# A change to a kernel

A Trainium2 kernel in raw Bass. Each change is traced through the code before it is run; then its result is given, and at the end why.

## The inputs

The reference program's inputs, by name, type and shape:

~~~text
x: float32 [4, 1024, 256]
ctx_768: float32 [4, 64, 192]
L0_xattn_Wq1: float32 [256, 1024]
L0_xattn_Wk1: float32 [256, 1024]
L0_xattn_Wv1: float32 [256, 1024]
L0_xattn_Wo1: float32 [1024, 256]
L0_xattn_bo1: float32 [256]
L0_xattn_Wq2: float32 [256, 1024]
L0_xattn_Wk2: float32 [192, 1024]
L0_xattn_Wv2: float32 [192, 1024]
L0_xattn_Wo2: float32 [1024, 256]
L0_xattn_bo2: float32 [256]
L0_xattn_Wp: float32 [256, 2048]
L0_xattn_bp: float32 [2048]
L0_xattn_W2: float32 [1024, 256]
L0_xattn_b2: float32 [256]
L0_xattn_g1: float32 [256]
L0_xattn_be1: float32 [256]
L0_xattn_g2: float32 [256]
L0_xattn_be2: float32 [256]
L0_xattn_g3: float32 [256]
L0_xattn_be3: float32 [256]
~~~

## The kernel

This version passes the check below. Parts that the changes do not touch are left out, as marked.

~~~python
from collections import namedtuple
from contextlib import ExitStack
import concourse.bass as bass
from concourse import mybir
from concourse.alu_op_type import AluOpType as ALU
F32 = mybir.dt.float32
F32R = mybir.dt.float32r
ACT = mybir.ActivationFunctionType
AX = mybir.AxisListType
PART = 128
BANK = 512
EPS = 1e-5
SEMAPHORES = """
    x_loaded0 x_loaded1 cols_loaded ctx_loaded wkv2_loaded0 wkv2_loaded1 wkv2_loaded2 wkv2_loaded3 wqk_loaded wv_loaded wq2_loaded wo2_loaded
    wo1_loaded rows_loaded bp_loaded keys2_stored values2_stored keys2_loaded values2_loaded wp_loaded w2_loaded
    xf_loaded0 xf_loaded1 xf_loaded2 xf_loaded3 x1_stored x2_stored y_stored
    const mask_made padded wqk_split wv_split ffn_split probs_added bias_added bias3_added scaled2 keys2_lo
# ... lines 18 to 24 stand in the diff
Semaphores = namedtuple("Semaphores", SEMAPHORES.split())
class Waits:
    def __init__(self, engine):
        self.engine, self.seen = engine, {}
    def wait_ge(self, semaphore, value):
        if self.seen.get(semaphore.name, 0) < value:
            self.engine.wait_ge(semaphore, value)
            self.seen[semaphore.name] = value
def numbered(keys):
    return {key: i + 1 for i, key in enumerate(keys)}
def block_kernel(nc, x, ctx, Wq1, Wk1, Wv1, Wo1, bo1, Wq2, Wk2, Wv2, Wo2, bo2, Wp, bp, W2, b2,
                 g1, be1, g2, be2, g3, be3, out):
    B, N, DIM = x.shape
# ... lines 38 to 45 left out
    KT = DIM // PART
    PAIRS = HEADS // 2
    TILES = N // PART
    CHUNKS = N // BANK
    TPC = BANK // PART
# ... lines 51 to 53 left out
    GROUPS_B = PAIRS // 4
    GROUPS = B * GROUPS_B
    BC = PAIRS * CHUNKS
    NC = B * BC
    PRING = PAIRS + 1
    ARING = 3
    NT = B * TILES
    ROUNDS = NC * TILES
    TERMS = ((0, 0), (0, 1), (1, 0))
    FIRST = ((0, 0),)
    stack = ExitStack()
    with stack:
# ... lines 66 to 69 left out
        def overlay(*specs):
            with ExitStack() as scope:
                return [scope.enter_context(nc.sbuf_tensor(n, [PART, *shape], dt)) for n, shape, dt in specs]
# ... lines 73 to 77 left out
        rows = sb("rows", [PART, 3, DIM])
        xres = sb("xres", [PART, 2, TILES, DIM])
        hT = sb("hT", [PART, 2, KT, N], F32R)
        xn = sb("xn", [PART, TPC, DIM])
# ... lines 82 to 94 left out
        (oT, pT, vT, acc, qk1, sums, qk0, shift, maxima, raw_qk, wqk, raw_v, wv, wo1) = overlay(
            ("oT", [PRING, N], F32),
            ("pT", [TILES, 2, BANK], F32),
            ("vT", [TILES, BANK], F32),
            ("acc", [ARING, 2, BANK], F32),
            ("qk1", [4, N], F32R),
            ("sums", [2, BANK], F32),
            ("qk0", [4, N], F32R),
            ("shift", [BANK], F32R),
            ("maxima", [PART], F32),
            ("raw_qk", [2, KT, PART], F32),
# ... lines 106 to 113 stand in the diff
            ("wq2T", [PAIRS, DIM], F32),
            ("oT_last", [N], F32),
            ("keys2", [B, KT, INNER], F32),
            ("kv2", [2, PAIRS, B * M], F32),
            ("wo2", [PAIRS, DIM], F32),
            ("ctx_sb", [2, CD], F32),
            ("ctxT", [2, B, M], F32))
        (values2,) = overlay(("values2", [B // 2, PAIRS, 2, DIM], F32))
        QF = 2 * FF // 4
        (wp0, wp1, wp2, wp3, _, crossB, valuesB_lo, turned_lo0, turned_lo1, w2, _, turned_lo2, _, valuesA, valuesA_lo, _,
         crossA, probs0, probs1, probs2, nmax2, lsum2, rsum2, _, turned0, turned1, turned2, valuesB) = overlay(
            *((f"wp{q}", [2, KT, 2, QF // 2], F32R) for q in range(4)),
            ("oT_rest", [N], F32),
            ("crossB", [2, KT, INNER], F32R),
            ("valuesB_lo", [PAIRS, DIM], F32R),
            *((f"turned_lo{n}", [PAIRS, PART], F32R) for n in range(2)),
            ("w2", [2, FT, DIM], F32R),
            ("acc_kept", [N], F32),
            ("turned_lo2", [PAIRS, PART], F32R),
            ("acc_rest", [N], F32),
            ("valuesA", [PAIRS, DIM], F32R),
            ("valuesA_lo", [PAIRS, DIM], F32R),
            ("sums_kept", [N], F32),
            ("crossA", [2, KT, INNER], F32R),
            *((f"probs{n}", [N], F32) for n in range(3)),
# ... lines 139 to 141 left out
            ("valuesB", [PAIRS, DIM], F32R))
        wp = (wp0, wp1, wp2, wp3)
        (wp0_in, wp1_in, wp2_in, wp3_in, _, w2_in) = overlay(
            *((f"wp{q}_in", [2, KT, 2, QF // 2], F32) for q in range(4)), ("before_w2", [9 * N], F32),
            ("w2_in", [2, FT, DIM], F32))
# ... lines 147 to 150 left out
        (_, uT0, _, uT1, _, gate, _, u_full) = overlay(
            ("wp_kept", [9 * N], F32),
            ("uT0", [2, FT, BANK], F32R),
            ("w2_kept", [7 * N], F32),
            ("uT1", [2, FT, BANK], F32R),
            ("crossA_kept", [N], F32),
            ("gate", [4, BANK], F32),
            ("probs_kept", [N + PART], F32),
            ("u_full", [3, BANK], F32))
        uT = (uT0, uT1)
        xf = xres[:, :, :, :].rearrange("p a (c t) n -> p (a c) t n", t=TPC)
        SC = [ps(f"score{i}", [PART, 2 * BANK]) for i in range(2)]
        FS = ps("first_score", [PART, 2 * BANK])
# ... lines 164 to 169 stand in the diff
        x2_dram = nc.dram_tensor("x_middle2", (NCH // 2, PART, TPC, DIM), F32, kind="Internal").ap()
        s = Semaphores(*(stack.enter_context(nc.semaphore(name)) for name in Semaphores._fields))
# ... lines 172 to 179 left out
        turn_of = {key: i for i, key in enumerate(TURNS)}
# ... lines 181 to 206 left out
        def weights_of(P):
            c = (P % PAIRS) * PART
            return slice(c, c + PART)
        CTX_BANKS = ("S0a", "S0b", "S1a", "S1b", "PV", "PJ")
        WQ2_BANKS = ("PV", "PJ", "S0a", "S0b")
        def fold_banks(n):
            return CTX_BANKS[2 * n % 6], CTX_BANKS[2 * n % 6 + 1]
        PASS_BANKS = (("T0", "T1"), ("PV", "PJ"))
# ... lines 215 to 220 left out
        def slot(C):
            P, c = divmod(C, CHUNKS)
            (b, n), D = divmod(C, BC), C // (4 * CHUNKS)
            jobs = [("max", C + 1, "T1")] if C + 1 < NC else []
# ... lines 225 to 232 stand in the diff
            jobs += [(*job, through[i % len(through)]) for i, job in enumerate(between)]
# ... lines 234 to 240 stand in the diff
            return jt
        @block.tensor
        def _(e):
            need = Waits(e)
            free = dict.fromkeys(banks, ((s.const, 0),))
            def bank_free(*names):
                for name in names:
                    for semaphore, value in free[name]:
                        need.wait_ge(semaphore, value)
            def turn_half(key, k, bank):
                need.wait_ge(*rows_there(key))
                need.wait_ge(s.const, 2)
                bank_free(bank)
# ... lines 254 to 257 left out
                free[bank] = ((s.hT_lo, turned_by(key, k)),)
            def turn_norm(key, through=("T0", "T1")):
                for k, bank in enumerate(through):
# ... lines 261 to 264 left out
            def context_turn():
                for a in range(2):
                    for k, rows_k in ((0, PART), (1, CREST)):
# ... lines 268 to 270 left out
                        bank_free(bank)
                        e.transpose(banks[bank][0:rows_k, 0:PART], ctx_sb[:, a, k * PART:k * PART + rows_k],
                                    ident[:, :]).then_inc(s.ctx_turned, 1)
                        free[bank] = ((s.ctx_copied, 2 * a + k + 1),)
# ... lines 275 to 298 left out
            def fold_keys(p):
# ... lines 300 to 309 left out
                for semaphore, bank in zip((s.keys2_v, s.keys2_a), fold_banks(p)):
                    free[bank] = ((semaphore, p + 1),)
# ... lines 312 to 325 left out
            def project_qk(P, u, bank="PJ"):
                kind, c = (1 if u < 2 else 0), u % 2
# ... lines 328 to 337 left out
            def project_v(D, jt, bank="PJ"):
                need.wait_ge(s.wv_split, 2 * (D + 1))
# ... lines 340 to 345 left out
                last.then_inc(s.v_projected, 1)
# ... lines 347 to 366 left out
            def score(R, part, head):
                C, jt = R // TILES, R % TILES
# ... lines 369 to 379 left out
                else:
# ... lines 381 to 383 left out
                    free[f"S{R % 2}" + "ab"[head]] = ((s.exponential, R + 1),)
            def attend(R):
                C, jt = R // TILES, R % TILES
                D, p = C // (4 * CHUNKS), C // CHUNKS % 4
                need.wait_ge(s.v_copied, TILES * D + jt + 1)
                need.wait_ge(s.exponential, R + 1)
                bank = "S0a" if C + 1 < NC else "PV"
                if jt == 0:
                    bank_free(bank)
                for head in range(2):
                    c0 = p * PART + head * DH
                    last = e.matmul(banks[bank][head * DH:(head + 1) * DH, :], vT[:, v_slot(D, jt), c0:c0 + DH],
                                    pT[:, jt, head, :], start=(jt == 0), stop=(jt == TILES - 1))
                last.then_inc(s.attended, 1)
                if jt == TILES - 1:
                    free[bank] = ((s.oT_written, C + 1),)
            def sum_keys(C, bank="PJ"):
                need.wait_ge(s.probs_added, (TILES - 1) * (C + 1))
                need.wait_ge(s.const, 5)
                bank_free(bank)
                for head in range(2):
                    last = e.matmul(banks[bank][head * DH:(head + 1) * DH, :], ones[:, :], acc[:, C % ARING, head, :],
                                    start=True, stop=True)
                last.then_inc(s.summed, 1)
                free[bank] = ((s.sum_copied, C + 1),)
            def sum_two(C, bank):
                need.wait_ge(s.probs_added, (TILES - 1) * (C + 2))
                need.wait_ge(s.const, 5)
                bank_free(bank)
                for o in range(2):
                    for head in range(2):
                        g = 2 * o + head
                        last = e.matmul(banks[bank][g * DH // 2:(g + 1) * DH // 2, :], ones[:, 0:DH // 2],
# ... lines 417 to 429 stand in the diff
                for job in jobs:
                    if job[0] == "qk":
# ... lines 432 to 436 left out
                    elif job[0] == "out1":
                        out1(*job[1:])
                    else:
                        turn_half(*job[1:])
            def score2(i):
                j, half_n = i // TILES, i // TPC % 2
                for half in range(2):
# ... lines 444 to 450 left out
                    bank_free(bank)
                    for n, (h, w) in enumerate(TERMS):
                        for k in range(KT):
                            last = e.matmul(banks[bank], hT[:, h, k, i % TILES * PART:(i % TILES + 1) * PART],
                                            keys_hl[j % 2][:, w, k, half * BANK:(half + 1) * BANK],
                                            start=(n == k == 0), stop=(n == 2 and k == KT - 1))
                    last.then_inc(s.scored2, 1)
                free[f"S{i % 2}a"] = ((s.exp2_first, i + 1),)
                free[f"S{i % 2}b"] = ((s.soft_sub, i + 1),)
            def turn2(i):
                for half in range(2):
                    bank = f"T{half}"
                    need.wait_ge(s.scaled2, i + 1)
                    bank_free(bank)
# ... lines 465 to 470 left out
            def out2(i):
# ... lines 472 to 475 left out
                for n, (w, v) in enumerate(TERMS):
                    if w:
                        need.wait_ge(s.p2T_v, 2 * i + 2)
# ... lines 479 to 499 left out
            def ffn_down(c, j):
                bank = ("PV", "PJ")[j % 2]
                need.wait_ge(s.u_hi, FT * (c + 1))
                need.wait_ge(s.u_lo, FT * (c + 1))
# ... lines 504 to 530 left out
            for C in range(NC):
                for jt in range(TILES):
                    for part in range(len(TERMS) + 1):
                        for head in range(2):
                            score(TILES * C + jt, part, head)
                    if C + 1 < NC:
                        for head in range(2):
                            first_score(*next_part(C + 1, jt), head)
# ... lines 539 to 542 left out
                for jt in range(TILES):
                    attend(TILES * C + jt)
                whole_array(slot(C))
            for i in range(NT + 3):
# ... lines 547 to 551 left out
                    score2(i)
                if i % TPC in (2, 3) and i // TPC + 1 < NCH:
                    turn_half((2, i // TPC + 1), i % TPC - 2, ("PJ", "PV")[i % 2])
# ... lines 555 to 561 stand in the diff
                    turn_norm((3, 0), ("S0a", "S0b"))
            for c in range(NCH + 1):
                for f in range(FT):
# ... lines 565 to 571 left out
        def _(e):
# ... lines 573 to 588 left out
            def ln_rows(key, root, src, mv, rs, slots=range(TPC)):
                need.wait_ge(s.ln_rstd, root)
                need.wait_ge(s.ln_turned, KT * turn_of[key])
                for j in slots:
                    e.tensor_scalar(xn[:, j, :], src(j), mv[:, j, 0:1], rs[:, j:j + 1],
                                    ALU.subtract, ALU.mult).then_inc(s.ln_rows, 1)
# ... lines 595 to 606 left out
            def turn_half(key, k, bank):
                hi, lo = (hT[:, w, k, key[1] % 2 * BANK:(key[1] % 2 + 1) * BANK] for w in range(2))
# ... lines 609 to 617 left out
                e.tensor_tensor(lo, banks[bank], hi.bitcast(F32), ALU.subtract).then_inc(s.hT_lo, 1)
# ... lines 619 to 640 left out
            def split_qk(P, u, bank="PJ"):
                kind, c = (1 if u < 2 else 0), u % 2
                span = slice(c * BANK, (c + 1) * BANK)
                need.wait_ge(s.split_hi, qk_of[P, u])
                hi, lo = (qk[P % 2][:, 2 * kind + w, span] for w in range(2))
                e.scalar_tensor_tensor(lo, banks[bank], SCALE if kind == 0 else 1.0, hi.bitcast(F32),
                                       ALU.mult, ALU.subtract).then_inc(s.split_lo, 1)
# ... lines 648 to 663 left out
                                banks[bank][:, 0:PART].unsqueeze(1).to_broadcast([PART, TPC, PART]),
                                mask[:, :].unsqueeze(2).to_broadcast([PART, TPC, PART]), ALU.mult).then_inc(s.shift_in, 1)
            def invert_sums(C, halves=(0, 1)):
# ... lines 667 to 672 stand in the diff
                e.tensor_tensor(xres[:, b % 2, t, :], banks[bank][:, 0:DIM], xres[:, b % 2, t, :], ALU.add
                                ).then_inc(s.x1_added, 1)
                need.wait_ge(s.x1_added, TILES * b + t + 1)
                ln_stats(xres[:, b % 2, t, :], mv2[:, TILES * b + t, :], (2, TILES * b + t))
            def whole_array(jobs):
                for job in jobs:
                    if job[0] == "qk":
                        split_qk(*job[1:])
                    elif job[0] == "out1":
                        out1(*job[1:])
# ... lines 683 to 686 left out
            def split_keys(k, half):
                hi, lo = (keys_hl[0][:, w, k, half * BANK:(half + 1) * BANK] for w in range(2))
                need.wait_ge(s.keys2_hi, k + 1)
                last = e.tensor_tensor(lo, lo.bitcast(F32), hi.bitcast(F32), ALU.subtract)
                if half:
                    last.then_inc(s.keys2_lo_v, 1)
            def soften2(i):
                P3 = probs[i % 3][:, :].rearrange("p (h m) -> p h m", h=HEADS)
                need.wait_ge(s.exp2, i + 1)
                e.tensor_reduce(lsum2[:, i % 2, HA:], P3[:, HA:], AX.X, ALU.add).then_inc(s.soft_sum, 1)
                need.wait_ge(s.soft_sum, i + 1)
                need.wait_ge(s.scaled2, max(i - 1, 0))
                e.reciprocal(rsum2[:, i % 2, :], lsum2[:, i % 2, :]).then_inc(s.soft_inverse, 1)
            def exponential2(i):
# ... lines 701 to 704 left out
                if i >= 2:
                    need.wait_ge(s.exp2, i - 1)
                    need.wait_ge(s.soft_sub, i - 1)
                e.tensor_reduce(nm, s3, AX.X, ALU.max, negate=True).then_inc(s.soft_max, 1)
                if i % TPC in (2, 3) and i // TPC + 1 < NCH:
                    turn_half((2, i // TPC + 1), i % TPC - 2, ("PJ", "PV")[i % 2])
                need.wait_ge(s.soft_max, i + 1)
                need.wait_ge(s.turned2, 2 * (i - 2) if i >= 3 else 0)
                need.wait_ge(s.max_turned, NC)
                e.tensor_tensor(P3[:, HB:], s3[:, HB:], nm[:, HB:].unsqueeze(2).to_broadcast([PART, HB, M]), ALU.add
                                ).then_inc(s.soft_sub, 1)
            def turn2(i):
                need.wait_ge(s.attended, ROUNDS)
                need.wait_ge(s.summed, summed_by(NC - 1))
                need.wait_ge(s.out2_product, max(i - 2, 0))
                for half in range(2):
                    hi, lo = (part[:, 4 * half:4 * half + 4, :].rearrange("p j n -> p (j n)") for part in turned[i % 3])
                    need.wait_ge(s.p2T_a, 2 * i + half + 1)
                    e.tensor_tensor(lo, banks[f"T{half}"], hi.bitcast(F32), ALU.subtract).then_inc(s.p2T_v, 1)
            def out2(i):
# ... lines 725 to 727 left out
                e.tensor_tensor(rows_of, banks[("PJ", "PV")[i % 2]][:, 0:DIM], rows_of, ALU.add
                                ).then_inc(s.x2_added, 1)
                need.wait_ge(s.x2_added, i + 1)
                ln_stats(rows_of, mv3[:, i, :], (3, i))
            def ffn_up(c, f):
# ... lines 733 to 736 left out
                need.wait_ge(s.u_lo, i - 2 if i >= 3 else 0)
                e.scalar_tensor_tensor(u_full[:, i % 3, :], banks[("S0b", "S1b")[f % 2]], bp_col[:, f:f + 1],
                                       gate[:, i % 4, :], ALU.add, ALU.mult).then_inc(s.gated, 1)
                need.wait_ge(s.u_hi, i + 1)
                need.wait_ge(s.gated, i + 1)
                need.wait_ge(s.down_product, TPC * (c - 1) if c >= 2 else 0)
                e.tensor_tensor(uT[c % 2][:, 1, f, :], u_full[:, i % 3, :], uT[c % 2][:, 0, f, :].bitcast(F32),
                                ALU.subtract).then_inc(s.u_lo, 1)
            def ffn_down(c, j):
                need.wait_ge(s.down_product, TPC * c + j + 1)
                need.wait_ge(s.bias3_added, c + 1)
                e.tensor_tensor(xf[:, c % 4, j, :], banks[("PV", "PJ")[j % 2]][:, 0:DIM], xf[:, c % 4, j, :],
                                ALU.add).then_inc(s.y_added, 1)
# ... lines 750 to 772 left out
            for C in range(NC):
                b, n = divmod(C, BC)
# ... lines 775 to 777 left out
                            row_max(*next_part(C + 1, i), head)
                    gather_max(C + 1)
                if C == NC - 1:
# ... lines 781 to 786 stand in the diff
                    stats1(b + 1, 2 * (n - 5))
                    stats1(b + 1, 2 * (n - 5) + 1)
                if n == BC - 6:
# ... lines 790 to 799 left out
            for i in range(NT + 3):
# ... lines 801 to 810 left out
                if i < TILES:
                    out1(B - 1, i, last_out1(i))
# ... lines 813 to 838 left out
        def _(e):
# ... lines 840 to 864 left out
            def hT_free(key):
                norm, i = key
                if norm == 1 and i >= CHUNKS:
                    b = i // CHUNKS
                    need.wait_ge(s.qk_projected, qk_of[PAIRS * b - 1, 2 + i % CHUNKS])
                    need.wait_ge(s.v_projected, GROUPS_B * TILES * b)
                elif norm == 2 and i < CHUNKS:
                    need.wait_ge(s.qk_projected, qk_of[PAIRS * B - 1, 2 + i])
                    need.wait_ge(s.v_projected, GROUPS * TILES)
# ... lines 874 to 893 left out
            def context_product(n):
                need.wait_ge(s.ctx_product, n + 1)
                e.copy(kv2[:, n // PAIRS, n % PAIRS, :], banks[CTX_BANKS[n % 6]][:, 0:B * M]).then_inc(s.kv2_a, 1)
# ... lines 897 to 907 left out
            def fold_values(n):
                half, b2 = divmod(n, B // 2)
                need.wait_ge(s.values2_product, n + 1)
                need.wait_ge(s.keys2_product, PAIRS)
                for head, bank in enumerate(fold_banks(n % 2)):
                    e.copy(values2[:, b2, 2 * half:2 * half + 2, head, :],
                           banks[bank].rearrange("p (o n) -> p o n", o=2)).then_inc(s.values2_a, 1)
            def split_qk(P, u, bank="PJ"):
                kind, c = (1 if u < 2 else 0), u % 2
# ... lines 917 to 919 left out
                e.activation(qk[P % 2][:, 2 * kind, c * BANK:(c + 1) * BANK], banks[bank], ACT.Copy,
                             scale=SCALE if kind == 0 else 1.0).then_inc(s.split_hi, 1)
            def copy_v(D, jt, bank="PJ"):
                n = TILES * D + jt
                need.wait_ge(s.v_projected, n + 1)
                need.wait_ge(s.values2_product, PAIRS // 2 * (B // 2))
                if D:
                    need.wait_ge(s.attended, (4 * CHUNKS * D - 1) * TILES + jt + 1)
                e.copy(vT[:, v_slot(D, jt), :], banks[bank]).then_inc(s.v_copied, 1)
            def exponential(R):
                jt = R % TILES
                need.wait_ge(s.scored, 2 * R + 2)
                need.wait_ge(s.keys2_stored, 16)
                if R >= TILES:
                    need.wait_ge(s.attended, R - TILES + 1)
                    need.wait_ge(s.probs_added, (TILES - 1) * (R // TILES - 1) + max(jt, 1))
                e.activation(pT[:, jt].rearrange("p h n -> p (h n)"), SC[R % 2][:, :], ACT.Exp
                             ).then_inc(s.exponential, 1)
            def write_oT(C):
                P, c = C // CHUNKS, C % CHUNKS
                need.wait_ge(s.attended, TILES * (C + 1))
                need.wait_ge(s.values2_stored, 16)
                if P >= PRING:
# ... lines 943 to 948 stand in the diff
                e.copy(sums[:, C % 2, :], banks[bank]).then_inc(s.sum_copied, 1)
            def copy_two(C, bank):
                need.wait_ge(s.summed, summed_by(C))
                for o in range(2):
                    need.wait_ge(s.oT_scaled, max(C + o - 1, 0))
                    for r in range(4):
                        g = 2 * o + r // 2
                        last = e.copy(sums[r * DH // 2:(r + 1) * DH // 2, o, :],
                                      banks[bank][g * DH // 2:(g + 1) * DH // 2, :])
                    last.then_inc(s.sum_copied, 1)
            def whole_array(jobs):
                for job in jobs:
# ... lines 961 to 966 left out
            def split_keys(j, k):
                hi, lo = (keys_hl[j % 2][:, w, k, :] for w in range(2))
                need.wait_ge(s.keys2_loaded, 16 * (j + 1))
                e.copy(hi, lo.bitcast(F32)).then_inc(s.keys2_hi, 1)
            def split_values(j, half):
                hi, lo = (part[:, 4 * half:4 * half + 4, :] for part in values[j % 2])
                need.wait_ge(s.values2_loaded, 32 * (j + 1))
                if j == 1:
                    need.wait_ge(s.out1_product, NT)
                e.copy(hi, lo.bitcast(F32)).then_inc(s.values2_hi, 1)
            def exponential2(i):
# ... lines 978 to 980 left out
                need.wait_ge(s.soft_max, i + 1)
# ... lines 982 to 984 left out
                need.wait_ge(s.soft_inverse, max(i - 1, 0))
# ... lines 986 to 989 left out
                need.wait_ge(s.soft_sub, i + 1)
                e.activation(probs[i % 3][:, BANK:], probs[i % 3][:, BANK:], ACT.Exp).then_inc(s.exp2, 1)
# ... lines 992 to 997 left out
            def ffn_up(c, f):
# ... lines 999 to 1002 left out
                need.wait_ge(s.gated, i - 3 if i >= 4 else 0)
                e.activation(gate[:, i % 4, :], banks[("S0a", "S1a")[f % 2]], ACT.Gelu,
                             bias=bp_col[:, FT + f:FT + f + 1]).then_inc(s.gelu, 1)
                need.wait_ge(s.gated, i + 1)
                need.wait_ge(s.down_product, TPC * (c - 1) if c >= 2 else 0)
                e.copy(uT[c % 2][:, 0, f, :], u_full[:, i % 3, :]).then_inc(s.u_hi, 1)
# ... lines 1009 to 1032 left out
            for C in range(NC):
                b, n = divmod(C, BC)
                norm_chunk = norm1 if b + 1 < B else norm2
                for jt in range(TILES):
                    exponential(TILES * C + jt)
                if n == BC - 7 and b + 1 < B:
                    ln_root(mv1[:, :, 1], (1, b + 1), (1, TILES * (b + 2) - 1))
                if n == BC - 7 and b + 1 == B:
                    ln_root(mv2[:, 0:NT - TILES, 1], (2, 0), (2, NT - TILES - 1))
                if n == BC - 7:
                    fetch_table(ACT.Exp, 2 + b)
                if n in (BC - 5, BC - 3):
                    norm_chunk(next_norm(b, int(n == BC - 3))[1])
                if C == NC - 2:
                    for k in range(KT):
                        split_keys(0, k)
                if C == NC - 1:
# ... lines 1050 to 1057 stand in the diff
                if i % TPC in (2, 3) and i // TPC + 1 < NCH:
                    turn_half((2, i // TPC + 1), i % TPC - 2, ("PJ", "PV")[i % 2])
                if i < NT:
# ... lines 1061 to 1082 left out
        def _(e):
            need = Waits(e)
            def split_weights(raw, hi, lo, semaphore, n):
                e.tensor_scalar(hi, raw, 1.0, 1.0, ALU.mult, ALU.mult).then_inc(semaphore, 1)
                need.wait_ge(semaphore, 2 * n + 1)
                e.tensor_tensor(lo, raw, hi.bitcast(F32), ALU.subtract).then_inc(semaphore, 1)
            def split_wqk(P):
                flat = "p i k n -> p (i k n)"
                need.wait_ge(s.wqk_loaded, 32 * (P + 1))
                need.wait_ge(s.qk_projected, 4 * (P - 1) if P >= 2 else 0)
                split_weights(raw_qk[:, :, :, :].rearrange(flat), wqk[:, P % 2, 0].rearrange(flat),
                              wqk[:, P % 2, 1].rearrange(flat), s.wqk_split, P)
            def split_wv(D):
# ... lines 1096 to 1101 stand in the diff
                b, t0 = i // CHUNKS, i % CHUNKS * TPC
                for t in range(t0, t0 + TPC):
                    need.wait_ge(*rows_there((1, i)))
# ... lines 1105 to 1112 left out
            def add_bias3(i):
                need.wait_ge(*rows_there((3, i)))
                need.wait_ge(s.rows_loaded, 48)
                e.tensor_tensor(xf[:, i % 4], xf[:, i % 4], rows[:, 2:3, :].to_broadcast([PART, TPC, DIM]), ALU.add
                                ).then_inc(s.bias3_added, 1)
            def add_probs(R):
                C, jt = R // TILES, R % TILES
                total = acc[:, C % ARING]
                need.wait_ge(s.exponential, R + 1)
                if jt == 1:
                    need.wait_ge(s.summed, summed_by(C - ARING) if C >= ARING else 0)
                    e.tensor_tensor(total, pT[:, jt - 1], pT[:, jt], ALU.add).then_inc(s.probs_added, 1)
                else:
                    need.wait_ge(s.probs_added, (TILES - 1) * C + jt - 1)
                    e.tensor_tensor(total, total, pT[:, jt], ALU.add).then_inc(s.probs_added, 1)
            def scale_oT(C):
                there = oT[:, C // CHUNKS % PRING, C % CHUNKS * BANK:(C % CHUNKS + 1) * BANK]
# ... lines 1130 to 1135 stand in the diff
                e.tensor_tensor(P3, P3, rsum2[:, i % 2, :].unsqueeze(2).to_broadcast([PART, HEADS, M]), ALU.mult
                                ).then_inc(s.scaled2, 1)
            def split_keys(j, k, half):
                hi, lo = (keys_hl[j % 2][:, w, k, half * BANK:(half + 1) * BANK] for w in range(2))
                need.wait_ge(s.keys2_hi, KT * j + k + 1)
                last = e.tensor_tensor(lo, lo.bitcast(F32), hi.bitcast(F32), ALU.subtract)
                if half:
                    last.then_inc(s.keys2_lo, 1)
            def split_values(j, half):
                hi, lo = (part[:, 4 * half:4 * half + 4, :] for part in values[j % 2])
                need.wait_ge(s.values2_hi, 2 * j + half + 1)
                e.tensor_tensor(lo, lo.bitcast(F32), hi.bitcast(F32), ALU.subtract).then_inc(s.values2_lo, 1)
            def split_ffn(n):
# ... lines 1149 to 1151 left out
                if n % 2:
                    part = slice(q * f4, (q + 1) * f4)
# ... lines 1154 to 1178 left out
            for C in range(NC):
                (P, c), (b, n) = divmod(C, CHUNKS), divmod(C, BC)
# ... lines 1181 to 1184 left out
                if C % (4 * CHUNKS) == 3 and C // (4 * CHUNKS) + 1 < GROUPS:
                    split_wv(C // (4 * CHUNKS) + 1)
                if b + 1 < B and n in (BC - 4, BC - 2):
# ... lines 1188 to 1193 stand in the diff
                if i == 3:
                    scale_oT(NC - 1)
                if 0 <= i - 1 < NT:
# ... lines 1197 to 1211 left out
        def _(e):
# ... lines 1213 to 1215 left out
            def load_wqk(P):
                need.wait_ge(s.wqk_split, 2 * P)
                for i, w in enumerate((Wq1, Wk1)):
                    e.dma_start(raw_qk[:, i], w.rearrange("(k p) n -> p k n", p=PART)[:, :, weights_of(P)]
                                ).then_inc(s.wqk_loaded, 16)
            def load_wv(D):
                c = D % GROUPS_B * BANK
                need.wait_ge(s.wv_split, 2 * D)
                e.dma_start(raw_v[:, :, :], Wv1.rearrange("(k p) n -> p k n", p=PART)[:, :, c:c + BANK]
# ... lines 1225 to 1229 left out
            def load_values2(j):
                b2, half = divmod(ORDER[j], 2)
                need.wait_ge(s.values2_stored, 16)
# ... lines 1233 to 1243 left out
            for i, w in enumerate((Wk2, Wv2)):
                for half in range(2):
                    part = slice(half * INNER // 2, (half + 1) * INNER // 2)
                    there = wkv2_loaded[2 * i + half]
                    e.dma_start(wkv2[:, i, 0, part], w[0:PART, part]).then_inc(there, 16)
                    e.dma_start(wkv2[0:CREST, i, 1, part], w[PART:CD, part]).then_inc(there, 16)
# ... lines 1250 to 1253 left out
            for i, v in enumerate((g1, be1, g2, be2, g3, be3)):
# ... lines 1255 to 1257 left out
            load_wv(0)
            for i, v in enumerate((bo1, bo2, b2)):
# ... lines 1260 to 1266 stand in the diff
            need.wait_ge(s.keys2_v, PAIRS)
            e.dma_start(keys2_dram, keys2[:, :, :, :].rearrange("p b k n -> p b (k n)")).then_inc(s.keys2_stored, 16)
            need.wait_ge(s.values2_a, PAIRS * (B // 2))
            e.dma_start(values2_dram, values2[:, :, :, :, :]).then_inc(s.values2_stored, 16)
            load_x(1)
            for P in range(B * PAIRS):
                if P % 4 == 0 and P // 4 + 1 < GROUPS:
                    load_wv(P // 4 + 1)
# ... lines 1275 to 1280 stand in the diff
                    need.wait_ge(s.x1_stored, 16 * b)
                    need.wait_ge(s.ln_agg, stat_of[2, TILES * b - 1])
                    if b + 1 < B:
                        load_x(b + 1)
# ... lines 1285 to 1290 stand in the diff
            need.wait_ge(s.max_turned, NC)
            load_values2(0)
            need.wait_ge(s.attended, ROUNDS)
            need.wait_ge(s.probs_added, (TILES - 1) * NC)
            load_keys2(1)
            load_values2(1)
            need.wait_ge(s.out1_product, NT)
# ... lines 1298 to 1303 left out
            for i in range(NCH // 2):
                need.wait_ge(s.x2_added, TPC * (i + 1))
# ... lines 1306 to 1315 left out
            for i in range(NCH):
                b, t0 = ORDER[FORDER[i] // CHUNKS], FORDER[i] % CHUNKS * TPC
                pieces = [slice(0, TPC)] if i + 1 < NCH else [slice(j, j + 1) for j in range(TPC)]
                for part in pieces:
                    need.wait_ge(s.y_added, TPC * i + part.stop)
                    e.dma_start(out[b, (t0 + part.start) * PART:(t0 + part.stop) * PART, :].rearrange(
                        "(t p) d -> p t d", p=PART), xf[:, i % 4, part]).then_inc(s.y_stored, 16)
# ... lines 1323 to 1328 stand in the diff
            need.wait_ge(s.x2_stored, 16 * NCH // 2)
            need.wait_ge(s.y_stored, 16 * (NCH + TPC - 1))
_NAMES = ["x", "ctx_768"] + ["L0_xattn_" + n for n in (
    "Wq1 Wk1 Wv1 Wo1 bo1 Wq2 Wk2 Wv2 Wo2 bo2 Wp bp W2 b2 g1 be1 g2 be2 g3 be3").split()]
def kernel(**inputs):
# ... lines 1334 to 1339 left out
    for name in _NAMES:
        a = np.ascontiguousarray(inputs[name])
        arrays[f"in_{name}"] = a
        args.append(nc.dram_tensor(f"in_{name}", a.shape, mb.dt.from_np(a.dtype), kind="ExternalInput").ap())
    shape = inputs["x"].shape
    args.append(nc.dram_tensor("out_x", shape, mb.dt.float32, kind="ExternalOutput").ap())
# ... lines 1346 to 1348 left out
~~~

## The check

Each version is built for the chip and then run in the instruction-level simulator with its race detector on. The run must end, and the outputs must be finite and agree with the reference within bounds. A version can fail by a data race, a semaphore race, a deadlock, NaN or inf, wrong values, a read of memory that it has not written, or a refusal by the build. The simulator fills memory that was never written with NaN and refuses most reads of bytes that still belong to an earlier tile.

## Change 1, to the kernel above

~~~diff
--- before.py
+++ after.py
@@ -18,7 +18,7 @@
     ctx_turned ctx_product wq2_turned keys2_product values2_product ln_turned qk_projected v_projected first_scored0 first_scored1
     max_turned scored attended summed out1_product scored2 turned2 out2_product up_product down_product
     ctx_copied wq2T_in_v keys2_v ln_stats ln_agg ln_rstd ln_rows ln_negated hT_full_v hT_lo split_lo row_max max_in
-    sum_inverse oT_scaled x1_added x2_added soft_max soft_sub soft_sum soft_inverse p2T_v gated u_lo y_added
+    sum_inverse oT_scaled oT_hi oT_lo wo1_hi wo1_lo wo1_stored wo1_hi_loaded wo1_again x1_added x2_added soft_max soft_sub soft_sum soft_inverse p2T_v gated u_lo y_added
     ln_root ln_centred ln_rows_a hT_hi hT_full kv2_a wq2T_in keys2_a values2_a split_hi v_copied shift_in exponential oT_written sum_copied
     keys2_hi keys2_lo_v exp2_first exp2 p2T_a gelu u_hi values2_hi values2_lo
 """
@@ -106,8 +106,16 @@
             ("wqk", [2, 2, 2, KT, PART], F32R),
             ("raw_v", [KT, BANK], F32),
             ("wv", [2, KT, BANK], F32R),
-            ("wo1", [PAIRS, DIM], F32))
+            ("wo1", [PAIRS, DIM], F32R))
         qk = (qk0, qk1)
+        _, *places = overlay(("oT_kept", [PRING, N], F32),
+                             *((f"oT_part{n}", [PAIRS, PART], F32R) for n in range(6)))
+        oT_parts = (places[0:2], places[2:4], places[4:6], places[0:2])
+        _, wo1_hi_in, wo1_in = overlay(
+            ("kept_all", [(PRING + TILES) * N + TILES * BANK + (2 * ARING + 3) * BANK + 8 * N + PART
+                          + 10 * KT * PART + KT * BANK], F32),
+            ("wo1_hi_in", [PAIRS, DIM], F32), ("wo1_in", [PAIRS, DIM], F32))
+        _, wo1_made = overlay(("oT_first", [PRING - 2, N], F32), ("wo1_made", [PAIRS, DIM], F32R))
         (wkv2, wq2, wq2T, _, keys2, kv2, wo2, ctx_sb, ctxT) = overlay(
             ("wkv2", [2, 2, INNER], F32),
             ("wq2", [KT, INNER], F32),
@@ -164,6 +172,7 @@
         PX = ps("attn_project", [PART, 2 * BANK])
         banks = {"S0a": SC[0][:, 0:BANK], "S0b": SC[0][:, BANK:], "S1a": SC[1][:, 0:BANK],
                  "S1b": SC[1][:, BANK:], "T0": FS[:, 0:BANK], "T1": FS[:, BANK:], "PV": PX[:, 0:BANK], "PJ": PX[:, BANK:]}
+        wo1_dram = nc.dram_tensor("wo1_hi", (PART, PAIRS * DIM), F32, kind="Internal").ap()
         keys2_dram = nc.dram_tensor("keys2_all", (PART, B, KT * INNER), F32, kind="Internal").ap()
         values2_dram = nc.dram_tensor("values2_all", (PART, B // 2, PAIRS, 2, DIM), F32, kind="Internal").ap()
         x1_dram = nc.dram_tensor("x_middle1", (B - 1, PART, TILES, DIM), F32, kind="Internal").ap()
@@ -225,8 +234,6 @@
             between = []
             if n - BC + 4 in range(CHUNKS if b + 1 < B else 1):
                 between += [("ln", next_norm(b, n - BC + 4), k) for k in range(KT)]
-            if b and n in (1, 2):
-                between += [("out1", b - 1, TPC * (n - 1) + t) for t in range(TPC)]
             if C % (4 * CHUNKS) == 4 * CHUNKS - 1 and D + 1 < GROUPS:
                 between += [("v", D + 1, jt) for jt in range(TILES)]
             through = ("PV", "T0") if between and between[0][0] == "ln" else ("PV", "S0b", "S1a")
@@ -234,7 +241,14 @@
             after = P + 1 + c
             if after < B * PAIRS:
                 jobs += [("qk", after, 1 - c, "S1b"), ("qk", after, 3 - c, "PJ")]
-            return jobs
+            return jobs + [("out1", *tile, through[i % len(through)]) for i, tile in enumerate(out1_tiles(C))]
+        def out1_tiles(C):
+            b, n = divmod(C, BC)
+            return [(b - 1, TPC * (n - 1) + t) for t in range(TPC)] if b and n in (1, 2) else []
+        def ring_pieces(b):
+            first = PAIRS * b % PRING
+            m = min(PAIRS, PRING - first)
+            return [(slice(first, first + m), slice(0, m))] + [(slice(0, PAIRS - m), slice(m, PAIRS))] * (m < PAIRS)
         def last_out1(i):
             return ("PJ", "PV")[(i + (i == 2)) % 2]
         def v_slot(D, jt):
@@ -417,13 +431,28 @@
                                         acc[:, (C + o) % ARING, head, :], start=True, stop=True)
                 last.then_inc(s.summed, 1)
                 free[bank] = ((s.sum_copied, C + 2),)
-            def out1(b, t, bank="PJ"):
+            def out1_whole(b, t, bank):
                 need.wait_ge(s.oT_scaled, BC * (b + 1) - (1 if t < TPC else 0))
-                need.wait_ge(s.wo1_loaded, 16)
+                need.wait_ge(s.wo1_again, 16)
                 bank_free(bank)
                 for p in range(PAIRS):
                     last = e.matmul(banks[bank][:, 0:DIM], oT[:, (PAIRS * b + p) % PRING, t * PART:(t + 1) * PART],
-                                    wo1[:, p, :], start=(p == 0), stop=(p == PAIRS - 1))
+                                    wo1_in[:, p, :], start=(p == 0), stop=(p == PAIRS - 1))
+                last.then_inc(s.out1_product, 1)
+                free[bank] = ((s.x1_added, TILES * b + t + 1),)
+            def out1(b, t, bank):
+                flat = "p w k n -> p (w k n)"
+                weights = (wv[:, :, :, :].rearrange(flat), wo1[:, :, :].rearrange("p q n -> p (q n)"))
+                need.wait_ge(s.wo1_hi_loaded, 16 * (b + 1))
+                need.wait_ge(s.wo1_lo, 4)
+                need.wait_ge(s.oT_hi, TILES * b + t + 1)
+                need.wait_ge(s.oT_lo, TILES * b + t + 1)
+                bank_free(bank)
+                for i, (o, w) in enumerate(TERMS):
+                    for p in range(PAIRS):
+                        last = e.matmul(banks[bank][:, 0:DIM], oT_parts[t % TPC][o][:, p, :],
+                                        weights[w][:, p * DIM:(p + 1) * DIM],
+                                        start=(i == p == 0), stop=(i == 2 and p == PAIRS - 1))
                 last.then_inc(s.out1_product, 1)
                 free[bank] = ((s.x1_added, TILES * b + t + 1),)
             def whole_array(jobs):
@@ -555,7 +584,7 @@
                 if 3 <= i < NT:
                     out2(i - 3)
                 if i < TILES:
-                    out1(B - 1, i, last_out1(i))
+                    out1_whole(B - 1, i, last_out1(i))
                 if i == 1:
                     sum_keys(NC - 1, "T0")
                 if i == NT:
@@ -667,6 +696,10 @@
                 part = slice(halves[0] * BANK // 2, (halves[-1] + 1) * BANK // 2)
                 need.wait_ge(s.sum_copied, C + 1)
                 e.reciprocal(sums[:, C % 2, part], sums[:, C % 2, part]).then_inc(s.sum_inverse, len(halves))
+            def split_wo1(q):
+                hi, lo = (w[:, 2 * q:2 * q + 2, :] for w in (wo1_made, wo1))
+                need.wait_ge(s.wo1_hi, q + 1)
+                e.tensor_tensor(lo, wo1_in[:, 2 * q:2 * q + 2, :], hi.bitcast(F32), ALU.subtract).then_inc(s.wo1_lo, 1)
             def out1(b, t, bank="PJ"):
                 need.wait_ge(s.out1_product, TILES * b + t + 1)
                 need.wait_ge(s.bias_added, bias_of[1, TILES * b + t])
@@ -781,6 +814,8 @@
                     split_keys(0, 0)
                     split_keys(0, 1)
                     split_keys(1, 0)
+                if 1 <= C <= 4:
+                    split_wo1(C - 1)
                 if C >= 2:
                     invert_sums(C - 2)
                 if b + 1 < B and 5 <= n < 5 + TILES // 2:
@@ -943,6 +978,20 @@
                     b = (P - PRING) // PAIRS
                     need.wait_ge(s.out1_product, TILES * b + TPC * (c + 1))
                 e.copy(oT[:, P % PRING, c * BANK:(c + 1) * BANK], banks["S0a" if C + 1 < NC else "PV"]).then_inc(s.oT_written, 1)
+            def split_wo1(q):
+                need.wait_ge(s.wo1_loaded, 16)
+                need.wait_ge(s.values2_stored, 16)
+                e.copy(wo1_made[:, 2 * q:2 * q + 2, :], wo1_in[:, 2 * q:2 * q + 2, :]).then_inc(s.wo1_hi, 1)
+            def split_oT(C, b, t):
+                j = t % TPC
+                need.wait_ge(s.oT_scaled, BC * (b + 1) - (1 if t < TPC else 0))
+                need.wait_ge(s.attended, TILES * C + 2 * j + 1)
+                need.wait_ge(s.probs_added, (TILES - 1) * C + max(2 * j, 1))
+                if j == 3:
+                    need.wait_ge(s.out1_product, TILES * b + t - j + 1)
+                for there, pairs in ring_pieces(b):
+                    last = e.copy(oT_parts[j][0][:, pairs, :], oT[:, there, t * PART:(t + 1) * PART])
+                last.then_inc(s.oT_hi, 1)
             def copy_sums(C, bank="PJ"):
                 need.wait_ge(s.summed, summed_by(C))
                 need.wait_ge(s.oT_scaled, C - 1)
@@ -1050,8 +1099,14 @@
                     copy_sums(C - 1, "T0")
                 elif C and C % 2 == 0:
                     copy_two(C - 2, "T0")
+                if C < 4:
+                    split_wo1(C)
+                for tile in out1_tiles(C)[0:3]:
+                    split_oT(C, *tile)
                 write_oT(C)
                 whole_array(slot(C))
+                for tile in out1_tiles(C)[3:]:
+                    split_oT(C, *tile)
             for i in range(NT + 3):
                 if 0 <= i - 2 < NT:
                     turn2(i - 2)
@@ -1096,6 +1151,7 @@
                 flat = "p k n -> p (k n)"
                 need.wait_ge(s.wv_loaded, 16 * (D + 1))
                 need.wait_ge(s.v_projected, TILES * D)
+                need.wait_ge(s.out1_product, D // 2 * TILES if D % 2 else 0)
                 split_weights(raw_v[:, :, :].rearrange(flat), wv[:, 0].rearrange(flat), wv[:, 1].rearrange(flat),
                               s.wv_split, D)
             def add_bias1(i):
@@ -1130,6 +1186,16 @@
                 need.wait_ge(s.sum_inverse, 2 * (C + 1))
                 need.wait_ge(s.oT_written, C + 1)
                 e.tensor_tensor(there, there, sums[:, C % 2, :], ALU.mult).then_inc(s.oT_scaled, 1)
+            def split_oT(C, b, t):
+                j = t % TPC
+                hi, lo = oT_parts[j]
+                need.wait_ge(s.oT_hi, TILES * b + t + 1)
+                need.wait_ge(s.attended, TILES * C + 2 * j + 2)
+                need.wait_ge(s.probs_added, (TILES - 1) * C + 2 * j + 1 if j < 3 else 0)
+                for there, pairs in ring_pieces(b):
+                    last = e.tensor_tensor(lo[:, pairs, :], oT[:, there, t * PART:(t + 1) * PART],
+                                           hi[:, pairs, :].bitcast(F32), ALU.subtract)
+                last.then_inc(s.oT_lo, 1)
             def scale2(i):
                 P3 = probs[i % 3][:, :].rearrange("p (h m) -> p h m", h=HEADS)
                 need.wait_ge(s.soft_inverse, i + 1)
@@ -1188,6 +1254,8 @@
                     add_bias1(CHUNKS * (b + 1) + (n == BC - 2))
                 for jt in range(1, TILES):
                     add_probs(TILES * C + jt)
+                    for tile in out1_tiles(C)[{4: slice(0, 2), 5: slice(2, 3), 6: slice(3, 4)}.get(jt, slice(0, 0))]:
+                        split_oT(C, *tile)
                     if C == NC - 1 and jt in (2, 4):
                         scale_oT(C - 3 + jt // 2)
             for i in range(NT + 3):
@@ -1260,7 +1328,7 @@
                 e.dma_start(rows[:, i, :], v.rearrange("(a n) -> a n", a=1).to_broadcast([PART, DIM])
                             ).then_inc(s.rows_loaded, 16)
             load_wqk(1)
-            e.dma_start(wo1[:, :, :], Wo1.rearrange("(q p) n -> p q n", p=PART)).then_inc(s.wo1_loaded, 16)
+            e.dma_start(wo1_in[:, :, :], Wo1.rearrange("(q p) n -> p q n", p=PART)).then_inc(s.wo1_loaded, 16)
             e.dma_start(bp_col[:, :], bp.rearrange("(f p) -> p f", p=PART),
                         allow_slow_non_contiguous=True).then_inc(s.bp_loaded, 16)
             need.wait_ge(s.keys2_a, PAIRS)
@@ -1275,6 +1343,16 @@
                 if P + 2 < B * PAIRS:
                     load_wqk(P + 2)
                 b = P // PAIRS
+                if P == 2:
+                    need.wait_ge(s.wo1_hi, 4)
+                    need.wait_ge(s.wo1_lo, 4)
+                    e.dma_start(wo1_dram, wo1_made[:, :, :].bitcast(F32).rearrange("p q n -> p (q n)")
+                                ).then_inc(s.wo1_stored, 16)
+                if P % PAIRS == 0 and b:
+                    need.wait_ge(s.wo1_stored, 16)
+                    need.wait_ge(s.v_projected, TILES * (GROUPS_B * b + 1))
+                    e.dma_start(wo1_hi_in[:, :, :].rearrange("p q n -> p (q n)"), wo1_dram
+                                ).then_inc(s.wo1_hi_loaded, 16)
                 if P % PAIRS == 1 and b:
                     need.wait_ge(s.x1_added, TILES * b)
                     e.dma_start(x1_dram[b - 1], xres[:, (b - 1) % 2]).then_inc(s.x1_stored, 16)
@@ -1285,6 +1363,8 @@
                     else:
                         load_x1(0)
                         load_x1(1)
+            need.wait_ge(s.out1_product, TILES * (B - 1))
+            e.dma_start(wo1_in[:, :, :], Wo1.rearrange("(q p) n -> p q n", p=PART)).then_inc(s.wo1_again, 16)
             need.wait_ge(s.scored, 2 * ROUNDS - 4 * TILES)
             load_keys2(0)
             need.wait_ge(s.scored, 2 * ROUNDS)
@@ -1323,6 +1403,7 @@
                 if i + 4 < NCH:
                     need.wait_ge(s.y_stored, 16 * (i + 1))
                     e.dma_start(xf[:, i % 4], x2_dram[FORDER[i + 4]]).then_inc(xf_loaded[i % 4], 16)
+            need.wait_ge(s.wo1_stored, 16)
             need.wait_ge(s.keys2_stored, 16)
             need.wait_ge(s.values2_stored, 16)
             need.wait_ge(s.x1_stored, 16 * (B - 1))
~~~

### Trace

1. The hunks, in order.
- Semaphores `oT_hi oT_lo wo1_hi wo1_lo wo1_stored wo1_hi_loaded wo1_again` are added.
- `wo1` becomes F32R. New overlays are six `oT_part` tiles, `wo1_hi_in`, `wo1_in` and `wo1_made`.
- A DRAM tensor `wo1_dram` is added.
- `slot` puts the out1 jobs last. `out1_tiles` and `ring_pieces` are new.
- TensorE gets `out1_whole` (plain fp32) and a three-term `out1`.
- VectorE gets `split_wo1` at C=1..4. ScalarE gets `split_wo1` at C<4 and `split_oT` around `write_oT` and the slot.
- GpSimd gets one more wait in `split_wv`, and `split_oT` after add_probs 4, 5 and 6.
- Sync loads `wo1_in`, stores `wo1_made` at P==2, loads `wo1_hi_in` at P=8, 16, 24, and reloads `wo1_in` late. A final wait on `wo1_stored` is added.

2. Shapes. The out1 weights need wv (2·KT·512) to equal PAIRS·DIM. The uses fit PAIRS=8, DIM=256, KT=2, N=1024, TILES=8, CHUNKS=2, BC=16, PRING=9, and probably B=4, NC=64. Bytes per partition:
- oT 0..36864, pT 36864..69632, vT to 86016, acc to 98304, qk1 to 114688.
- sums to 118784, qk0 to 135168, shift to 137216, maxima to 137728, raw_qk to 139776.
- wqk to 147968, raw_v to 152064, wv 152064..160256, wo1 160256..168448.

`kept_all` is 17408+4096+4608+8192+128+2560+1024 = 38016 floats = 152064 bytes. So `wo1_hi_in` is exactly wv and `wo1_in` is exactly wo1. Each `oT_part` is 4096 bytes, one pT[jt] slice. `wo1_made` starts at 7·4096 = 28672 and ends at 36864, which is oT slots 7 and 8.

3. Do the oT parts overwrite live pT? Take C=17, b=0, tiles 0..3.
- ScalarE j=0 writes pT[0] after attended 8C+1 and probs 7C+1. j=1 writes pT[2] after 8C+3 and 7C+2. j=2 writes pT[4] after 8C+5 and 7C+4. These counts match the last readers.
- GpSimd writes pT[1] after attended 8C+2, pT[3] after 8C+4 with probs 7C+3, and pT[5] after 8C+6 with probs 7C+5, placed after add_probs(5).
- j=3 reuses pT[0] after `out1_product` covers tile 0. Its lo follows `oT_hi` of tile 3.

The next `exponential` writes pT behind `scored` 2R+2. Those score matmuls follow slot(17) on TensorE, whose matmuls complete in program order, so the out1 reads are over. Closed by that wait.

4. Can GpSimd, stopped at jt=6 for tile 3, starve the loop? It waits for ScalarE after slot(17). ScalarE needs all attends of C, and these need exponentials, not add_probs(7). The printed ScalarE sum work uses C-1 or C-2, so probs of C are not demanded. Tile 0's product needs only hi and lo of tile 0, given after jt=4. The left-out job lines cannot be checked, but no printed wait closes a cycle.

5. The ring. For b=0 the pieces are slots 0..7. For b=1, first=8 and m=1 give 8→0 and 0..6→1..7. For b=2, first=7 and m=2. `write_oT(18)` overwrites slot 0, first half, after out1_product 4, reached in slot(17). `write_oT(19)` waits for 8, reached in slot(18). Both splits precede the product through `oT_hi` and `oT_lo`, so their reads are covered too.

6. The wv reuse. At P=8 sync waits for v_projected 24, given by the D=2 jobs at C=15. TensorE waits for `wo1_hi_loaded` 16. `split_wv(3)` at C=19 waits for out1_product 8, given by C=18. For b=3 the values are v_projected 56 at C=47 and out1_product 24 at C=50, before the split at C=51. `load_wqk(10)` is issued before the wait at P=8, so nothing at C=16 or C=17 starves.

7. The lo of wo1 is written in place over `wo1_in`, element by element, after `wo1_hi` q+1. ScalarE waited for `wo1_loaded`, so VectorE is covered. The store at P=2 waits for hi 4 and lo 4, reached by VectorE at C=4. `load_wqk(4)` is already out, and wqk 5 is used from C=7. No cycle shows. The reload of `wo1_in` waits for out1_product 24 and `out1_whole` waits for `wo1_again`.

8. Operands. GpSimd's new instruction reads SBUF only. The stationary and moving operands of the new matmuls are both F32R, and the output is 256 columns, half a bank. `start` is set only at i=p=0. The hi weights arrive by DMA through the F32 alias, with values already rounded by the ScalarE copy. The Trainium skill does not say whether a builder check looks at that alias.

9. Who protects `wo1_made`? Before its first write, `split_wo1` waits for `values2_stored` 16, which covers the values2 bytes. Afterwards its readers are VectorE (`wo1_lo`) and the DMA `e.dma_start(wo1_dram, wo1_made...)`, which raises `wo1_stored`. The next writer is ScalarE in `write_oT`: P=7, so C=14 and 15, slot 7, then C=16 and 17, slot 8. Its printed waits are attended 8(C+1), values2_stored 16, and a ring wait only `if P >= PRING`. None concerns `wo1_stored`.

10. Is there an indirect path? `wo1_stored` is new, so unchanged hidden lines cannot wait on it. Its only waiter is sync, first at P=8. After the P=8 wait, sync issues the `wo1_hi_in` load, first needed by out1 in slot(17), which ScalarE enters after `write_oT(17)`. The next wqk, P=11, is used from C=19. wqk 8, 9 and 10, used at C=14..17, were issued before that wait. So no semaphore path leads from the store's completion to the writes at C=14..17.

11. Could queue order replace it? `load_wqk(5)` follows the store on the same queue, and its completion does reach ScalarE long before C=14. The Trainium skill's DMA page says a later descriptor's completion on one engine's queue implies earlier reads there are over. It also says that completion is not FIFO per issuing engine and that the completion semaphore is the ordering an author has. With both transfers spread over all 16 engines the bytes are probably safe in time. A detector that follows only the store's own semaphore would still see an unordered DMA read and ScalarE write. The passing code waits explicitly for its other printed stores before reusing their source: `keys2_stored`, `values2_stored`, `x1_stored`, `y_stored`.

12. Weighing. The pT, wv and ring reuses close. The one open place is oT slots 7 and 8, read by the `wo1_dram` store and rewritten by `write_oT(14)` with no wait on `wo1_stored`. It is unordered by semaphores on every schedule. The forecast is a data race there. The doubt is whether the detector accepts queue order for this read.

Verdict before the run: it fails with a data race (chance of passing: 36 in 100).

### Result

The version read memory that it had not written, or went out of bounds.

~~~text
RuntimeError: Attempt to read data for sbuf tensor wv (id: 40) accessed memory that's potentially conflicting with
  - wo1_hi_in (line 72, 
~~~

## Trying a fix

The message names a read through `wv` and bytes that still belong to `wo1_hi_in`; it is cut after "line 72,". Change 1 lets Sync write `wo1_hi_in` by DMA, while the new TensorE `out1` takes `weights[0]` from `wv`. By the sizes likely from the code, 2 * 2 * 512 equals 8 * 256 elements, so the second name covers all of the first. The semaphore count orders the accesses, yet no write through `wv` follows the DMA. The repair supplies one. An in-place ScalarE copy from `wo1_hi_in` to `wv`, before the first tile's split, also makes the F32R operand an engine's F32R result, as `split_wo1` does for `wo1`; aiming the DMA at a bitcast of `wv` would not. `wo1` itself is written through its own name. Step 9's missing wait on `wo1_stored` is added too.

~~~diff
--- before.py
+++ after.py
@@ -19,5 +19,5 @@
     max_turned scored attended summed out1_product scored2 turned2 out2_product up_product down_product
     ctx_copied wq2T_in_v keys2_v ln_stats ln_agg ln_rstd ln_rows ln_negated hT_full_v hT_lo split_lo row_max max_in
-    sum_inverse oT_scaled oT_hi oT_lo wo1_hi wo1_lo wo1_stored wo1_hi_loaded wo1_again x1_added x2_added soft_max soft_sub soft_sum soft_inverse p2T_v gated u_lo y_added
+    sum_inverse oT_scaled oT_hi oT_lo wo1_hi wo1_lo wo1_stored wo1_hi_loaded wo1_hi_ready wo1_again x1_added x2_added soft_max soft_sub soft_sum soft_inverse p2T_v gated u_lo y_added
     ln_root ln_centred ln_rows_a hT_hi hT_full kv2_a wq2T_in keys2_a values2_a split_hi v_copied shift_in exponential oT_written sum_copied
     keys2_hi keys2_lo_v exp2_first exp2 p2T_a gelu u_hi values2_hi values2_lo
@@ -444,5 +444,5 @@
                 flat = "p w k n -> p (w k n)"
                 weights = (wv[:, :, :, :].rearrange(flat), wo1[:, :, :].rearrange("p q n -> p (q n)"))
-                need.wait_ge(s.wo1_hi_loaded, 16 * (b + 1))
+                need.wait_ge(s.wo1_hi_ready, b + 1)
                 need.wait_ge(s.wo1_lo, 4)
                 need.wait_ge(s.oT_hi, TILES * b + t + 1)
@@ -978,4 +978,5 @@
                     b = (P - PRING) // PAIRS
                     need.wait_ge(s.out1_product, TILES * b + TPC * (c + 1))
+                need.wait_ge(s.wo1_stored, 16 if P >= PRING - 2 else 0)
                 e.copy(oT[:, P % PRING, c * BANK:(c + 1) * BANK], banks["S0a" if C + 1 < NC else "PV"]).then_inc(s.oT_written, 1)
             def split_wo1(q):
@@ -983,4 +984,8 @@
                 need.wait_ge(s.values2_stored, 16)
                 e.copy(wo1_made[:, 2 * q:2 * q + 2, :], wo1_in[:, 2 * q:2 * q + 2, :]).then_inc(s.wo1_hi, 1)
+            def place_wo1_hi(b):
+                need.wait_ge(s.wo1_hi_loaded, 16 * (b + 1))
+                e.copy(wv[:, :, :, :].rearrange("p w k n -> p (w k n)"),
+                       wo1_hi_in[:, :, :].rearrange("p q n -> p (q n)")).then_inc(s.wo1_hi_ready, 1)
             def split_oT(C, b, t):
                 j = t % TPC
@@ -1102,4 +1107,6 @@
                 if C < 4:
                     split_wo1(C)
+                if b and n == 1:
+                    place_wo1_hi(b - 1)
                 for tile in out1_tiles(C)[0:3]:
                     split_oT(C, *tile)
~~~

TensorE now reads `wv` only after ScalarE has written every element through that name, and copying already rounded values again leaves them unchanged. At C=17 ScalarE waits for a load whose printed condition is met by C=15, so no new cycle shows. `split_wv` still follows the products. The store wait is met long before C=14. The remaining risk is a fault after C=17, which the first run never reached, in the split tiles or left-out job lines. Chance of passing: 77 in 100.

The patched version passed the check.

The run confirms that the read is accepted once ScalarE writes `wv` (not run on a chip). The copy puts the same rounded values on the same bytes, so it only quiets the check. "no write through `wv` follows the DMA" is too wide: `split_wv(3)` follows at C=19, after the read. The wait on `wo1_stored` is added order that no run tested alone. ScalarE now waits for the load before `write_oT(17)`.

## Why change 1 failed

The rule comes from the message and the stated check: most reads must use the name under which their bytes were last written. Before the change, up to the last `project_v`, the printed writes to these bytes, in `split_wv`, and likely the reads in `project_v`, all went through `wv`. A chip would not be harmed by the refused read: with the sizes of step 2 both names give the same addresses, and the Trainium skill's page "DMA: Bandwidth & Descriptors" says that the full 16 means the data has landed.

The trace in hindsight. Step 2 computed the overlay's addresses and stopped there. Steps 6 and 8 then took bytes loaded "through the F32 alias" as readable under the other name; step 8 asked only about a builder check. Setting the DMA's destination beside the source of `weights[0]` would have shown the mismatch. Step 12 therefore wrongly counted the wv reuse as closed and called oT slots 7 and 8 the one open place.

Steps 9 to 12 expected a race between the `wo1_dram` store and `write_oT(14)`. The run of change 1 reported none, although `out1(0, 0)` waits, through `oT_hi`, for `oT_scaled` 15 and so comes after `write_oT(14)`. Step 12 called the pair unordered by semaphores on every schedule and forecast a race from it, but step 11 held a possible order: within one ring a later packet's write comes after an earlier packet's read, and the completion of `load_wqk(5)` reaches ScalarE long before C=14. That covers the store only if every ring that reads for it also carries a later packet of that load. Why no race was reported is not shown, and the patched version cannot settle it, because it adds the wait on `wo1_stored`.

To carry over. When a change parks data in an existing buffer through a second overlay name, check for each read which name last wrote those bytes. Equal addresses and a correct semaphore wait do not satisfy this checker; a last write through the reader's own name does.
